# LSTM layer followed by a conditioned GRU layer with residual sum

A Trainium2 kernel in raw Bass, and a series of changes to it. Each change is traced through the code, then its result is given.

The kernel runs an LSTM over the sequence and, `LAG` = 3 steps behind it, a GRU whose input is the LSTM output plus `x`; the output adds the GRU state to that input. Every engine but sync walks its own `slot(t)` for `T + LAG` trips: PE does the matmuls, the scalar engine the tanh activations and the bias seeding of PSUM, the vector engine the gate arithmetic, gpsimd the sums `X1` and `Y`, and sync most loads and the stores. Biases are copied into PSUM banks that a zero matmul has opened, and later matmuls with `start=False` add to them; `lstm_ps`, `rh_ps` and `z_ps` each alternate between two banks. All order between engines comes from explicit counting semaphores, and an engine also waits on some of its own earlier instructions.

## The inputs

The reference program's inputs, by name, type and shape:

~~~text
x: float32 [32, 32, 128]
cond_1024: float32 [32, 128]
L0_cond_Wx: float32 [128, 512]
L0_cond_Wh: float32 [128, 512]
L0_cond_b: float32 [512]
L1_cond_W_z: float32 [128, 128]
L1_cond_U_z: float32 [128, 128]
L1_cond_C_z: float32 [128, 128]
L1_cond_b_z: float32 [128]
L1_cond_W_r: float32 [128, 128]
L1_cond_U_r: float32 [128, 128]
L1_cond_C_r: float32 [128, 128]
L1_cond_b_r: float32 [128]
L1_cond_W: float32 [128, 128]
L1_cond_U: float32 [128, 128]
L1_cond_C: float32 [128, 128]
L1_cond_b: float32 [128]
~~~

## The kernel

This version passes the check below.

~~~python
import concourse.bass as bass
from concourse import mybir
from contextlib import ExitStack
F32 = mybir.dt.float32
BF16 = mybir.dt.bfloat16
F16 = mybir.dt.float16
ALU = mybir.AluOpType
ACT = mybir.ActivationFunctionType
def lstm_then_gru_residual(nc, x, cond, Wx, Wh, b, W_z, U_z, C_z, b_z, W_r, U_r, C_r, b_r, W, U, C, b_h, out):
    N, T, D = x.shape
    P = 128
    assert D == P and Wx.shape[1] == 4 * P and T % 4 == 0 and 4 * N == P
    NG = 4
    L = NG * N
    TG = P // N
    Q = T // TG
    NP = T // 2
    LAG = 3
    TAIL = 512
    FILL = 128
    BUSY = 8
    x_groups = x.rearrange("b (q t) d -> q t b d", t=TG)
    out_groups = out.rearrange("b (q t) d -> q t b d", t=TG)
    ctx = ExitStack()
    with ctx:
        def sb(name, shape, dt=F32):
            return ctx.enter_context(nc.sbuf_tensor(name, shape, dt))
        def bank(name):
            return ctx.enter_context(nc.psum_tensor(name, [P, 512], F32))
        def sem(name):
            return ctx.enter_context(nc.semaphore(name))
        ident = sb("ident", [P, P])
        x_rows = sb("x_rows", [P, Q, D])
        cond_rows = sb("cond_rows", [N, D])
        X2 = sb("X2", [P, T * N])
        condT = sb("condT", [P, N])
        Wx_raw = sb("Wx_raw", [P, NG * P])
        Wh_raw = sb("Wh_raw", [P, NG * P])
        Wx_s = sb("Wx_s", [P, NG * P])
        condT_half = sb("condT_half", [P, N])
        Wh_part = sb("Wh_part", [P, 3, NG * P], BF16)
        Wh_left = sb("Wh_left", [P, 1, NG * P])
        gW_raw = sb("gW_raw", [P, 3, P])
        gU_raw = sb("gU_raw", [P, 3, P])
        gC = sb("gC", [P, 3, P])
        gW = sb("gW", [P, 3, P])
        gU = sb("gU", [P, 3, P])
        gb = sb("gb", [P, 3])
        V_rh = sb("V_rh", [P, 2, 2, N])
        V_z = sb("V_z", [P, 2, N])
        b_cols = sb("b_cols", [P, NG])
        b_wide = sb("b_wide", [P, TG, NG, N])
        gates = sb("gates", [P, 2, 5 * N])
        vu = sb("vu", [P, 2, 2 * N])
        th = sb("th", [P, 2, N])
        H = sb("H", [P, 4 * N])
        H_part = sb("H_part", [P, 2, 2, N], F16)
        X1 = sb("X1", [P, 4 * N])
        G = sb("G", [P, 4 * N])
        tr = sb("tr", [P, 2, N])
        tz = sb("tz", [P, 2, N])
        hh = sb("hh", [P, 2, N])
        RH = sb("RH", [P, 2, N])
        An = sb("An", [P, 2, N])
        Pz = sb("Pz", [P, 2, N])
        Y = sb("Y", [P, 4 * N])
        y_rows = sb("y_rows", [P, D])
        warm = sb("warm", [P, 1])
        busy = sb("busy", [P, P], BF16)
        lstm_ps = [bank("lstm_ps0"), bank("lstm_ps1")]
        rh_ps = [bank("rh_ps0"), bank("rh_ps1")]
        z_ps = [bank("z_ps0"), bank("z_ps1")]
        xT_ps = [rh_ps[0], z_ps[0], z_ps[1]]
        idle_ps = bank("idle_ps")
        XT_GROUPS = [(0, 1), (1, 4), (4, 8)]
        y_ps = bank("y_ps")
        cond_ps = y_ps
        x0_in = sem("x0_in")
        x_in = sem("x_in")
        cond_in = sem("cond_in")
        wx_in = sem("wx_in")
        wh_in = sem("wh_in")
        b_in = sem("b_in")
        gw_in = sem("gw_in")
        gu_in = sem("gu_in")
        gc_in = sem("gc_in")
        gb_in = sem("gb_in")
        ident_zero = sem("ident_zero")
        ident_ready = sem("ident_ready")
        opened = sem("opened")
        xT_ready = sem("xT_ready")
        condT_ps_ready = sem("condT_ps_ready")
        x2_ready = sem("x2_ready")
        condT_ready = sem("condT_ready")
        wx_ready = sem("wx_ready")
        wh_step = sem("wh_step")
        wh_left_ready = sem("wh_left_ready")
        wh_ready = sem("wh_ready")
        b_ready = sem("b_ready")
        gw_ready = sem("gw_ready")
        gu_ready = sem("gu_ready")
        v_ps_ready = sem("v_ps_ready")
        v_ready = sem("v_ready")
        lstm_seeded = sem("lstm_seeded")
        gru_seeded = sem("gru_seeded")
        warm_zero = sem("warm_zero")
        busy_zero = sem("busy_zero")
        c_ready = sem("c_ready")
        h_hi_ready = sem("h_hi_ready")
        h_ready = sem("h_ready")
        h_lo_ready = sem("h_lo_ready")
        g_ready = sem("g_ready")
        lstm_pre = sem("lstm_pre")
        gates_ready = sem("gates_ready")
        vu_ready = sem("vu_ready")
        th_ready = sem("th_ready")
        r_pre = sem("r_pre")
        z_pre = sem("z_pre")
        r_ready = sem("r_ready")
        z_ready = sem("z_ready")
        rh_ready = sem("rh_ready")
        hh_pre = sem("hh_pre")
        hh_ready = sem("hh_ready")
        pz_ready = sem("pz_ready")
        x1_ready = sem("x1_ready")
        x1_used = sem("x1_used")
        y_ready = sem("y_ready")
        yT_ready = sem("yT_ready")
        y_rows_ready = sem("y_rows_ready")
        out_done = sem("out_done")
        block = ctx.enter_context(nc.Block())
        def r_cols(g):
            return rh_ps[g // 2 % 2][:, g % 2 * 2 * N:g % 2 * 2 * N + N]
        def hh_cols(g):
            return rh_ps[g // 2 % 2][:, g % 2 * 2 * N + N:g % 2 * 2 * N + 2 * N]
        def z_cols(g):
            return z_ps[g // 2 % 2][:, g % 2 * N:g % 2 * N + N]
        def run_slots(slot):
            for t in range(T + LAG):
                slot(t)
        @block.sync
        def _(sp):
            sp.dma_start(x_rows[:, 0, :], x_groups[0]).then_inc(x0_in, 16)
            sp.dma_start(b_cols[:, :], b.rearrange("(g d) -> d g", g=NG), allow_slow_non_contiguous=True).then_inc(b_in, 16)
            sp.dma_start(Wh_raw[:, :], Wh).then_inc(wh_in, 16)
            for j in range(TG):
                sp.dma_start(x_rows[j * N:(j + 1) * N, 1:Q, :],
                             x.rearrange("b (q t) d -> t b q d", t=TG)[j, :, 1:Q, :]).then_inc(x_in, 16)
            for j, w in enumerate((C_r, C_z, C)):
                sp.dma_start(gC[:, j, :], w).then_inc(gc_in, 16)
            for j, w in enumerate((b_r, b_z, b_h)):
                sp.dma_start(gb[:, j:j + 1], w.rearrange("(d a) -> d a", a=1)).then_inc(gb_in, 16)
            for j, w in enumerate((W_r, W_z, W)):
                sp.dma_start(gW_raw[:, j, :], w).then_inc(gw_in, 16)
            for j, w in enumerate((U_r, U_z, U)):
                sp.dma_start(gU_raw[:, j, :], w).then_inc(gu_in, 16)
            with sp.Fori(0, Q) as q:
                sp.wait_ge(y_rows_ready, q + 1)
                sp.dma_start(out_groups[bass.ds(q, 1)], y_rows[:, :]).then_inc(out_done, 16)
            sp.wait_ge(out_done, 16 * Q)
        @block.gpsimd
        def _(pool):
            nc.gpsimd.memset(ident[:, :], 0.0).then_inc(ident_zero, 1)
            pool.wait_ge(ident_zero, 1)
            nc.gpsimd.affine_select(out=ident[:, :], in_=ident[:, :], compare_op=ALU.not_equal, fill=1.0,
                                    base=0, pattern=[[-1, P]], channel_multiplier=1).then_inc(ident_ready, 1)
            def slot(t):
                if t % 2 == 0 and 2 <= t <= T:
                    p = t // 2 - 1
                    pool.wait_ge(h_ready, 2 * p + 2)
                    if p in (0, 2, 8):
                        pool.wait_ge(x2_ready, 1 + (p > 0) + (p > 2))
                    if p >= 2:
                        pool.wait_ge(x1_used, p - 1)
                        pool.wait_ge(y_ready, p - 1)
                    c = 2 * p % 4 * N
                    nc.gpsimd.tensor_tensor(X1[:, c:c + 2 * N], X2[:, p * 2 * N:(p + 1) * 2 * N],
                                            H[:, c:c + 2 * N], ALU.add).then_inc(x1_ready, 1)
                if t % 2 == 0 and t >= 4:
                    p = t // 2 - 2
                    pool.wait_ge(g_ready, 2 * p + 3)
                    if p % 2 == 0 and p >= 2:
                        pool.wait_ge(yT_ready, p // 2)
                    c = 2 * p % 4 * N
                    nc.gpsimd.tensor_tensor(Y[:, c:c + 2 * N], X1[:, c:c + 2 * N], G[:, c:c + 2 * N],
                                            ALU.add).then_inc(y_ready, 1)
            run_slots(slot)
        @block.scalar
        def _(act):
            act.dma_start(Wx_raw[:, :], Wx).then_inc(wx_in, 16)
            act.dma_start(cond_rows[:, :], cond).then_inc(cond_in, 16)
            act.wait_ge(warm_zero, 1)
            nc.scalar.activation(warm[:, :], warm[:, :], ACT.Tanh)
            def seed_lstm(k):
                nc.scalar.copy(lstm_ps[k % 2][:, :], b_wide[:, :, :, :].rearrange("p t g n -> p (t g n)")
                               ).then_inc(lstm_seeded, 1)
            def seed_gru(p):
                nc.scalar.copy(rh_ps[p % 2][:, 0:4 * N], V_rh[:, :, :, :].rearrange("p t g n -> p (t g n)")
                               ).then_inc(gru_seeded, 1)
                nc.scalar.copy(z_ps[p % 2][:, 0:2 * N], V_z[:, :, :].rearrange("p t n -> p (t n)")
                               ).then_inc(gru_seeded, 1)
            act.wait_ge(b_ready, NG)
            act.wait_ge(opened, 2)
            seed_lstm(0)
            act.wait_ge(condT_ps_ready, 1)
            nc.scalar.mul(condT_half[:, :], cond_ps[:, 0:N], 0.5).then_inc(condT_ready, 1)
            nc.scalar.copy(condT[:, :], cond_ps[:, 0:N]).then_inc(condT_ready, 1)
            def x2_copy(i):
                a, e = XT_GROUPS[i]
                act.wait_ge(xT_ready, i + 1)
                nc.scalar.mul(X2[:, a * P:e * P], xT_ps[i][:, 0:(e - a) * P], 2.0).then_inc(x2_ready, 1)
            x2_copy(0)
            def wh_part(k, src, scale_ifo, scale_g):
                nc.scalar.mul(Wh_part[:, k, 0:3 * P], src[:, 0:3 * P], scale_ifo).then_inc(wh_step, 1)
                nc.scalar.mul(Wh_part[:, k, 3 * P:], src[:, 3 * P:], scale_g).then_inc(wh_step, 1)
            act.wait_ge(wh_in, 16)
            wh_part(0, Wh_raw, 0.25, 0.5)
            act.wait_ge(wh_left_ready, 2)
            wh_part(1, Wh_left[:, 0, :], 1.0, 1.0)
            def slot(t):
                g = t - LAG
                if t < T:
                    act.wait_ge(lstm_pre, t + 1)
                    nc.scalar.activation(gates[:, t % 2, 0:L], lstm_ps[t // TG % 2][:, t % TG * L:(t % TG + 1) * L],
                                         ACT.Tanh).then_inc(gates_ready, 1)
                if g >= 0:
                    act.wait_ge(r_pre, g + 1)
                    nc.scalar.activation(tr[:, g % 2, :], r_cols(g), ACT.Tanh).then_inc(r_ready, 1)
                    act.wait_ge(z_pre, g + 1)
                    nc.scalar.activation(tz[:, g % 2, :], z_cols(g), ACT.Tanh).then_inc(z_ready, 1)
                if t < T:
                    act.wait_ge(c_ready, t + 2)
                    nc.scalar.activation(th[:, t % 2, :], gates[:, (t + 1) % 2, L:L + N], ACT.Tanh,
                                         scale=0.5).then_inc(th_ready, 1)
                if g >= 0:
                    act.wait_ge(hh_pre, g + 1)
                    nc.scalar.activation(hh[:, g % 2, :], hh_cols(g), ACT.Tanh).then_inc(hh_ready, 1)
                if t < 2:
                    x2_copy(t + 1)
                if t == 0:
                    seed_lstm(1)
                if t == 1:
                    act.wait_ge(gw_in, 48)
                    nc.scalar.mul(gW[:, 0:2, :], gW_raw[:, 0:2, :], 0.25).then_inc(gw_ready, 1)
                    nc.scalar.mul(gW[:, 2, :], gW_raw[:, 2, :], 0.5).then_inc(gw_ready, 1)
                    act.wait_ge(v_ready, 3)
                    act.wait_ge(opened, 5)
                    seed_gru(0)
                if t == 2:
                    act.wait_ge(opened, 6)
                if t % 2 == 0 and 2 <= t < T:
                    if t >= 4:
                        act.wait_ge(hh_ready, t - 2)
                    seed_gru(t // 2)
                if t % TG == TG - 1 and t // TG + 2 < Q:
                    act.wait_ge(gates_ready, t + 1)
                    seed_lstm(t // TG + 2)
            run_slots(slot)
        @block.vector
        def _(dve):
            nc.vector.memset(busy[:, :], 0.0).then_inc(busy_zero, 1)
            nc.vector.memset(warm[:, :], 0.0).then_inc(warm_zero, 1)
            nc.vector.memset(gates[:, 0, L:L + N], 0.0).then_inc(c_ready, 1)
            nc.vector.memset(G[:, 3 * N:4 * N], 0.0).then_inc(g_ready, 1)
            def lstm_weights(dst, raw, arrived, ready):
                dve.wait_ge(arrived, 16)
                nc.vector.tensor_scalar(dst[:, 0:3 * P], raw[:, 0:3 * P], 0.25, None, ALU.mult).then_inc(ready, 1)
                nc.vector.tensor_scalar(dst[:, 3 * P:], raw[:, 3 * P:], 0.5, None, ALU.mult).then_inc(ready, 1)
            dve.wait_ge(b_in, 16)
            for g in range(NG):
                nc.vector.tensor_scalar(b_wide[:, :, g, :], b_cols[:, g:g + 1].rearrange("p (a b) -> p a b", a=1)
                                        .to_broadcast([P, TG, N]), 0.5 if g < 3 else 1.0, None,
                                        ALU.mult).then_inc(b_ready, 1)
            lstm_weights(Wx_s, Wx_raw, wx_in, wx_ready)
            def wh_split():
                dve.wait_ge(wh_step, 2)
                for c, e, f in ((0, 3 * P, 0.25), (3 * P, 4 * P, 0.5)):
                    nc.vector.scalar_tensor_tensor(out=Wh_left[:, 0, c:e], in0=Wh_raw[:, c:e], scalar=f,
                                                   in1=Wh_part[:, 0, c:e], op0=ALU.mult,
                                                   op1=ALU.subtract).then_inc(wh_left_ready, 1)
                dve.wait_ge(wh_step, 4)
                nc.vector.tensor_tensor(Wh_part[:, 2, :], Wh_left[:, 0, :], Wh_part[:, 1, :],
                                        ALU.subtract).then_inc(wh_ready, 1)
            wh_split()
            def v_setup():
                dve.wait_ge(gb_in, 48)
                dve.wait_ge(v_ps_ready, 1)
                for g, dst in enumerate((V_rh[:, :, 0, :], V_z[:, :, :], V_rh[:, :, 1, :])):
                    nc.vector.tensor_scalar(dst, cond_ps[:, 128 + g * N:128 + (g + 1) * N]
                                            .rearrange("p (a n) -> p a n", a=1).to_broadcast([P, 2, N]),
                                            gb[:, g:g + 1], 0.5 if g < 2 else 1.0,
                                            ALU.add, ALU.mult).then_inc(v_ready, 1)
            def stt(out_, in0, scalar, in1, op0, op1):
                return nc.vector.scalar_tensor_tensor(out=out_, in0=in0, scalar=scalar, in1=in1, op0=op0, op1=op1)
            def slot(t):
                g = t - LAG
                b_, gb_ = t % 2, g % 2
                hc, gc, gp = t % 4 * N, g % 4 * N, (g - 1) % 4 * N
                if t < T:
                    if t == 0:
                        dve.wait_ge(c_ready, 1)
                    dve.wait_ge(gates_ready, t + 1)
                    stt(vu[:, b_, :], gates[:, b_, 0:2 * N], 1.0, gates[:, b_, 3 * N:5 * N],
                        ALU.add, ALU.mult).then_inc(vu_ready, 1)
                if g >= 0:
                    dve.wait_ge(r_ready, g + 1)
                    stt(RH[:, gb_, :], tr[:, gb_, :], 1.0, G[:, gp:gp + N], ALU.add, ALU.mult).then_inc(rh_ready, 1)
                if t < T:
                    dve.wait_ge(vu_ready, t + 1)
                    stt(gates[:, 1 - b_, L:L + N], vu[:, b_, N:2 * N], 0.5, vu[:, b_, 0:N],
                        ALU.mult, ALU.add).then_inc(c_ready, 1)
                if g >= 0:
                    dve.wait_ge(z_ready, g + 1)
                    stt(An[:, gb_, :], tz[:, gb_, :], -1.0, G[:, gp:gp + N], ALU.add, ALU.mult)
                if t < T:
                    dve.wait_ge(th_ready, t + 1)
                    stt(H_part[:, b_, 0, :], gates[:, b_, 2 * N:3 * N], 1.0, th[:, b_, :],
                        ALU.add, ALU.mult).then_inc(h_hi_ready, 1)
                    stt(H[:, hc:hc + N], gates[:, b_, 2 * N:3 * N], 1.0, th[:, b_, :],
                        ALU.add, ALU.mult).then_inc(h_ready, 1)
                if g >= 0:
                    dve.wait_ge(hh_ready, g + 1)
                    stt(Pz[:, gb_, :], tz[:, gb_, :], 1.0, hh[:, gb_, :], ALU.add, ALU.mult).then_inc(pz_ready, 1)
                if t < T - 1:
                    dve.wait_ge(h_ready, t + 1)
                    nc.vector.tensor_tensor(H_part[:, b_, 1, :], H[:, hc:hc + N], H_part[:, b_, 0, :],
                                            ALU.subtract).then_inc(h_lo_ready, 1)
                if g >= 0:
                    dve.wait_ge(pz_ready, g + 1)
                    stt(G[:, gc:gc + N], An[:, gb_, :], -0.5, Pz[:, gb_, :], ALU.mult, ALU.add).then_inc(g_ready, 1)
                if t == 0:
                    v_setup()
                if t == 1:
                    dve.wait_ge(gu_in, 48)
                    nc.vector.tensor_scalar(gU[:, :, :], gU_raw[:, :, :], 0.25, None, ALU.mult).then_inc(gu_ready, 1)
                if t % TG == 3 and t >= 7:
                    y_out(t // TG - 1)
            def y_out(q):
                dve.wait_ge(yT_ready, q + 1)
                if q >= 1:
                    dve.wait_ge(out_done, 16 * q)
                nc.vector.tensor_scalar(y_rows[:, :], y_ps[:, 0:P], 0.5, None, ALU.mult).then_inc(y_rows_ready, 1)
            run_slots(slot)
            y_out(Q - 1)
        @block.tensor
        def _(pe):
            def mm(out_, lhsT, rhs):
                return nc.tensor.matmul(out_, lhsT, rhs, start=False, stop=False, skip_group_check=True)
            def x_transpose(i):
                a, e = XT_GROUPS[i]
                pe.wait_ge(x0_in if i == 0 else x_in, 16 if i == 0 else 16 * TG)
                for q in range(a, e):
                    last = nc.tensor.transpose(xT_ps[i][:, (q - a) * P:(q - a + 1) * P], x_rows[:, q, :], ident[:, :])
                last.then_inc(xT_ready, 1)
            def gate_cols(k, g):
                return lstm_ps[k % 2][:, :].rearrange("p (t w) -> p t w", t=TG)[:, :, g * N:(g + 1) * N]
            def lstm_x(k, g):
                mm(gate_cols(k, g), Wx_s[:, g * P:(g + 1) * P], X2[:, k * P:(k + 1) * P])
            def gru_x(p, j):
                a = 2 * p % 4 * N
                if j == 1:
                    dst = z_ps[p % 2][:, 0:2 * N]
                else:
                    dst = rh_ps[p % 2][:, 0:4 * N].rearrange("p (t w) -> p t w", t=2)[:, :, j // 2 * N:(j // 2 + 1) * N]
                return mm(dst, gW[:, j, :], X1[:, a:a + 2 * N])
            def zeros(bank_, cols=512):
                return nc.tensor.matmul(bank_[:, 0:cols], busy[:, :], busy[:, 0:1].to_broadcast([P, cols]),
                                        start=True, stop=True, skip_group_check=True)
            def keep_busy(n, cols=512):
                for _ in range(n):
                    zeros(idle_ps, cols)
            def open_bank(bank_):
                zeros(bank_).then_inc(opened, 1)
            pe.wait_ge(busy_zero, 1)
            open_bank(lstm_ps[0])
            open_bank(lstm_ps[1])
            keep_busy(BUSY)
            pe.wait_ge(ident_ready, 1)
            pe.wait_ge(cond_in, 16)
            nc.tensor.transpose(cond_ps[:, 0:N], cond_rows[:, :], ident[0:N, 0:N]).then_inc(condT_ps_ready, 1)
            x_transpose(0)
            keep_busy(2)
            pe.wait_ge(wx_ready, 2)
            pe.wait_ge(x2_ready, 1)
            pe.wait_ge(lstm_seeded, 1)
            for g in range(NG):
                lstm_x(0, g)
            pe.wait_ge(condT_ready, 2)
            pe.wait_ge(wh_in, 16)
            def recurrent(t, g, part, hpart):
                return mm(gate_cols(t // TG, g)[:, t % TG, :], Wh_part[:, part, g * P:(g + 1) * P],
                          H_part[:, (t - 1) % 2, hpart, :])
            def slot(t):
                k, s_ = t // TG, t % TG
                g = t - LAG
                if t == 0:
                    for gate in range(NG):
                        last = mm(gate_cols(0, gate)[:, 0, :], Wh_raw[:, gate * P:(gate + 1) * P],
                                  condT[:, :] if gate == 3 else condT_half[:, :])
                    last.then_inc(lstm_pre, 1)
                elif t < T:
                    if t == 1:
                        pe.wait_ge(wh_step, 4)
                        pe.wait_ge(wh_ready, 1)
                    pe.wait_ge(h_hi_ready, t)
                    for gate in range(NG):
                        for part in range(3):
                            recurrent(t, gate, part, 0)
                    pe.wait_ge(h_lo_ready, t)
                    for gate in range(NG):
                        for part in range(2):
                            last = recurrent(t, gate, part, 1)
                    last.then_inc(lstm_pre, 1)
                if t == 0:
                    x_transpose(1)
                    pe.wait_ge(gc_in, 48)
                    for j in range(3):
                        last = nc.tensor.matmul(cond_ps[:, 128 + j * N:128 + (j + 1) * N], gC[:, j, :], condT[:, :],
                                                start=(j == 0), stop=True, skip_group_check=True)
                    last.then_inc(v_ps_ready, 1)
                if t == 1:
                    x_transpose(2)
                if t == 0:
                    keep_busy(2)
                if t == 1:
                    pe.wait_ge(x2_ready, 2)
                    open_bank(rh_ps[0])
                    open_bank(rh_ps[1])
                    open_bank(z_ps[0])
                if t == 2:
                    pe.wait_ge(x2_ready, 3)
                    open_bank(z_ps[1])
                if g >= 0:
                    gp = (g - 1) % 4 * N
                    if g == 0:
                        pe.wait_ge(gu_ready, 1)
                    pe.wait_ge(g_ready, g + 1)
                    mm(r_cols(g), gU[:, 0, :], G[:, gp:gp + N]).then_inc(r_pre, 1)
                    mm(z_cols(g), gU[:, 1, :], G[:, gp:gp + N]).then_inc(z_pre, 1)
                if t % 2 == 0 and 2 <= t <= T:
                    p = t // 2 - 1
                    if p == 0:
                        pe.wait_ge(gw_ready, 2)
                    pe.wait_ge(gru_seeded, 2 * p + 2)
                    pe.wait_ge(x1_ready, p + 1)
                    gru_x(p, 0)
                    gru_x(p, 1)
                if s_ % 2 == 1 and k + 1 < Q:
                    if s_ == 1:
                        pe.wait_ge(lstm_seeded, k + 2)
                    lstm_x(k + 1, s_ - 1)
                    lstm_x(k + 1, s_)
                if g >= 0:
                    pe.wait_ge(rh_ready, g + 1)
                    mm(hh_cols(g), gU[:, 2, :], RH[:, g % 2, :]).then_inc(hh_pre, 1)
                if t % 2 == 0 and 2 <= t <= T:
                    gru_x(t // 2 - 1, 2).then_inc(x1_used, 1)
                if s_ == 3 and t >= 7:
                    y_transpose(k - 1)
                if t < T:
                    keep_busy(1, FILL)
                else:
                    keep_busy(1, TAIL)
            def y_transpose(q):
                pe.wait_ge(y_ready, 2 * q + 2)
                if q >= 1:
                    pe.wait_ge(y_rows_ready, q)
                nc.tensor.transpose(y_ps[:, 0:P], Y[:, :], ident[:, :]).then_inc(yT_ready, 1)
            run_slots(slot)
            y_transpose(Q - 1)
_INS = ['x', 'cond_1024', 'L0_cond_Wx', 'L0_cond_Wh', 'L0_cond_b',
        'L1_cond_W_z', 'L1_cond_U_z', 'L1_cond_C_z', 'L1_cond_b_z',
        'L1_cond_W_r', 'L1_cond_U_r', 'L1_cond_C_r', 'L1_cond_b_r',
        'L1_cond_W', 'L1_cond_U', 'L1_cond_C', 'L1_cond_b']
def kernel(**inputs):
    import numpy as _np
    import concourse.bacc as _bacc
    from concourse import mybir as _mybir
    from concourse.bass_utils import run_bass_kernel_spmd as _run
    nc = _bacc.Bacc("TRN2", target_bir_lowering=False, num_devices=1)
    arrays, args = {}, []
    for name in _INS:
        a = _np.ascontiguousarray(inputs[name])
        arrays[f"in_{name}_dram"] = a
        args.append(nc.dram_tensor(f"in_{name}_dram", a.shape, _mybir.dt.from_np(a.dtype), kind="ExternalInput").ap())
    args.append(nc.dram_tensor("out_0_dram", inputs["x"].shape, _mybir.dt.float32, kind="ExternalOutput").ap())
    lstm_then_gru_residual(nc, *args)
    r = _run(nc, [arrays], core_ids=[0])
    return r.results[0]["out_0_dram"]
~~~

## The check

Each version is built for the chip and then run in the instruction-level simulator with its race detector on. The run must end, and the outputs must be finite and agree with the reference within bounds. A version can fail by a data race (a PSUM bank conflict among them), a semaphore race, a deadlock, NaN or inf, wrong values, a read of memory that it has not written, or a refusal by the build. The simulator fills memory that was never written with NaN and refuses most reads of bytes that still belong to an earlier tile.

## Change 1, to the kernel above

~~~diff
--- before.py
+++ after.py
@@ -141,7 +141,6 @@
         @block.sync
         def _(sp):
             sp.dma_start(x_rows[:, 0, :], x_groups[0]).then_inc(x0_in, 16)
-            sp.dma_start(b_cols[:, :], b.rearrange("(g d) -> d g", g=NG), allow_slow_non_contiguous=True).then_inc(b_in, 16)
             sp.dma_start(Wh_raw[:, :], Wh).then_inc(wh_in, 16)
             for j in range(TG):
                 sp.dma_start(x_rows[j * N:(j + 1) * N, 1:Q, :],
@@ -164,6 +163,7 @@
             pool.wait_ge(ident_zero, 1)
             nc.gpsimd.affine_select(out=ident[:, :], in_=ident[:, :], compare_op=ALU.not_equal, fill=1.0,
                                     base=0, pattern=[[-1, P]], channel_multiplier=1).then_inc(ident_ready, 1)
+            pool.dma_start(b_cols[:, :], b.rearrange("(g d) -> d g", g=NG), allow_slow_non_contiguous=True).then_inc(b_in, 16)
             def slot(t):
                 if t % 2 == 0 and 2 <= t <= T:
                     p = t // 2 - 1
~~~

The edit moves the `dma_start` that loads `b_cols` from the sync engine's queue to gpsimd's, where it is issued after the `affine_select` on `ident`. Two things are to be checked: whether `pool` reaches that `dma_start` without waiting on anything that itself depends on `b_in`, and whether the vector engine's wait on `b_in` covers the whole load before `b_wide` is computed from `b_cols`.

Before the moved call `pool` runs the `memset` of `ident`, `pool.wait_ge(ident_zero, 1)` and the `affine_select`. The one wait is met by `pool`'s own `memset`, which increments `ident_zero`; neither instruction reads anything derived from `b_cols`. `ident_ready` is raised by the `affine_select`, ahead of the load, so PE's wait on `ident_ready` does not depend on the load. Sync has no wait on `b_in`, so its queue loses only a load. `pool` reaches the `dma_start` without a circle, and the call still carries `allow_slow_non_contiguous=True` for the step of 128.

`b_in` has this single DMA as its source, raising it by 16. The Trainium skill's page on DMA says that on the gpsimd path all 16 engines post one increment each after their data, and that only the full 16 means everything has landed. `dve.wait_ge(b_in, 16)` stands before the loop of four `tensor_scalar` that reads `b_cols`, and no other engine reads it. The four `b_ready` increments then meet `act.wait_ge(b_ready, NG)` before `seed_lstm(0)`, so the seeds hold the right biases.

Verdict: it passes the check.

Result: the version passed the check.

## Change 2, to the kernel above

~~~diff
--- before.py
+++ after.py
@@ -249,11 +249,8 @@
                 if t == 2:
                     act.wait_ge(opened, 6)
                 if t % 2 == 0 and 2 <= t < T:
-                    if t >= 4:
-                        act.wait_ge(hh_ready, t - 2)
                     seed_gru(t // 2)
                 if t % TG == TG - 1 and t // TG + 2 < Q:
-                    act.wait_ge(gates_ready, t + 1)
                     seed_lstm(t // TG + 2)
             run_slots(slot)
         @block.vector
~~~

The edit removes two waits of the scalar engine on its own semaphores: `hh_ready` before `seed_gru(t // 2)` and `gates_ready` before `seed_lstm(t // TG + 2)`. Two things are to be checked: whether the activation reading `hh_cols` is ordered before `seed_gru` overwrites that `rh_ps` bank, and whether the activation reading the last step of an `lstm_ps` bank is ordered before `seed_lstm` overwrites it.

In slot 4, `g` is 1 and `hh_cols(1)` is columns 96 to 127 of `rh_ps[0]`. The activation that reads them is followed directly by `seed_gru(2)`, whose first copy writes columns 0 to 127 of `rh_ps[2 % 2]`, the same bank. The engine's last wait is `hh_pre` 2, placed before the read. It reaches back through `rh_ready` 2 and `r_ready` 2 to the activation into `tr`, and no further. The Trainium skill's page on ScalarE says that back-to-back activations overlap, so queue order is no proof that the read is over. The write of `rh_ps[0]` is unordered against it. The second copy, into `z_ps[0]`, lacks cover against the `tz` read in the same way, but it comes later.

At `t` 3, `seed_lstm(2)` overwrites `lstm_ps[0]`, whose last step was read by the activation raising `gates_ready` to 4. Between them stands `act.wait_ge(c_ready, t + 2)`, count 5. That increment follows `vu_ready` 4, which follows `gates_ready` 4. This place stays ordered without the removed wait; the race is in slot 4.

Verdict: it fails with a data race.

Result: the version failed with a data race.

~~~text
RaceCondition: Single-core race (core 0)
WRITE(rh_ps0) without proper synchronization with prior op READ(rh_ps0) which is Activation instruction #37, but this WRITE is only synchronized with Activation instructions through #34.
Prior Instruction I-263 : ACT Activation wait:S[hh_pre]>=2 out=[dt.float32@hh_set+32:[[64, 128], [1, 32]]] in=[dt.float32@rh_ps0_set+96:[[512, 128], [1, 32]], 0, 1, 0] func=ActivationFunctionType.Tanh  update:S[hh_ready]++1
Current Instruction I-264 : ACT TensorCopy out=[dt.float32@rh_ps0_set:[[512, 128], [1, 128]]] in=[dt.float32@V_rh_set:[[128, 128], [1, 128]]]  update:S[gru_seeded]++1
~~~

## Change 3, on top of change 1

~~~diff
--- before.py
+++ after.py
@@ -135,12 +135,17 @@
             return rh_ps[g // 2 % 2][:, g % 2 * 2 * N + N:g % 2 * 2 * N + 2 * N]
         def z_cols(g):
             return z_ps[g // 2 % 2][:, g % 2 * N:g % 2 * N + N]
+        def b_over_group(g):
+            return b_cols[:, g:g + 1].rearrange("p (a b) -> p a b", a=1).to_broadcast([P, TG, N])
+        def gate_scale(g):
+            return 0.5 if g < 3 else 1.0
         def run_slots(slot):
             for t in range(T + LAG):
                 slot(t)
         @block.sync
         def _(sp):
             sp.dma_start(x_rows[:, 0, :], x_groups[0]).then_inc(x0_in, 16)
+            sp.dma_start(Wx_raw[:, :], Wx).then_inc(wx_in, 16)
             sp.dma_start(Wh_raw[:, :], Wh).then_inc(wh_in, 16)
             for j in range(TG):
                 sp.dma_start(x_rows[j * N:(j + 1) * N, 1:Q, :],
@@ -151,8 +156,6 @@
                 sp.dma_start(gb[:, j:j + 1], w.rearrange("(d a) -> d a", a=1)).then_inc(gb_in, 16)
             for j, w in enumerate((W_r, W_z, W)):
                 sp.dma_start(gW_raw[:, j, :], w).then_inc(gw_in, 16)
-            for j, w in enumerate((U_r, U_z, U)):
-                sp.dma_start(gU_raw[:, j, :], w).then_inc(gu_in, 16)
             with sp.Fori(0, Q) as q:
                 sp.wait_ge(y_rows_ready, q + 1)
                 sp.dma_start(out_groups[bass.ds(q, 1)], y_rows[:, :]).then_inc(out_done, 16)
@@ -163,7 +166,15 @@
             pool.wait_ge(ident_zero, 1)
             nc.gpsimd.affine_select(out=ident[:, :], in_=ident[:, :], compare_op=ALU.not_equal, fill=1.0,
                                     base=0, pattern=[[-1, P]], channel_multiplier=1).then_inc(ident_ready, 1)
-            pool.dma_start(b_cols[:, :], b.rearrange("(g d) -> d g", g=NG), allow_slow_non_contiguous=True).then_inc(b_in, 16)
+            for j, w in enumerate((U_r, U_z, U)):
+                pool.dma_start(gU_raw[:, j, :], w).then_inc(gu_in, 16)
+            pool.wait_ge(b_in, 16)
+            for g in range(NG):
+                nc.gpsimd.tensor_scalar(b_wide[:, :, g, :], b_over_group(g), gate_scale(g), None,
+                                        ALU.mult).then_inc(b_ready, 1)
+            pool.wait_ge(wh_step, 4)
+            nc.gpsimd.tensor_tensor(Wh_part[:, 2, 2 * P:], Wh_left[:, 0, 2 * P:], Wh_part[:, 1, 2 * P:],
+                                    ALU.subtract).then_inc(wh_ready, 1)
             def slot(t):
                 if t % 2 == 0 and 2 <= t <= T:
                     p = t // 2 - 1
~~~

The edit adds a `Wx_raw` load on sync, moves the `gU_raw` loads to gpsimd in place of its `b_cols` load, and has gpsimd compute `b_wide` and part of `Wh_part[:, 2, :]`. Two things are to be checked: whether a DMA fills `b_cols` and raises `b_in` to 16, and whether all writes of `Wx_raw`, `b_wide` and `Wh_part` are ordered against each other and their readers.

The version it starts from loads `b_cols` with one `dma_start` on `pool`, and the edit deletes that line. Sync gains only the `Wx_raw` load, so no line writes `b_cols` or raises `b_in`. `pool.wait_ge(b_in, 16)` and `dve.wait_ge(b_in, 16)` can never pass: a deadlock, which appears only once all other work has stopped. Both engines halt there, before the doubled writes of `b_wide` and of `Wh_part[:, 2, 2 * P:]`.

`Wx_raw` has two writers. `act.dma_start(Wx_raw[:, :], Wx).then_inc(wx_in, 16)` is the scalar engine's first line, and the new `sp.dma_start(Wx_raw[:, :], Wx)` is sync's second. Neither queue waits before its load, so both fill the same 128 rows together. The Trainium skill's page on DMA says that only a waited semaphore orders two DMAs, and that two in flight on one semaphore can complete a count between them. So `wx_in` at 16 would not prove that either copy is whole. This race between two writes of `Wx_raw` arises at the start of the run, ahead of the deadlock.

Verdict: it fails with a data race.

Result: the version failed with a data race.

~~~text
RaceCondition: Single-core race (core 0)
WRITE(Wx_raw) without proper synchronization with prior op WRITE(Wx_raw) that updates wx_in to 16, but this WRITE only waited on wx_in >= 0. Both are SDMA packets (numbered per (queue, engine) ring, over the whole run, in the order their producers registered them): prior is packets on HWDGE queue of Activation (qActDynamicHW) engines 0,1,2,3,4,5,6,7,8,9,10,11,12,13,14,15 (#0 on engine 0); current is packets on HWDGE queue of SP (qSPDynamicHW) engines 0,1,2,3,4,5,6,7,8,9,10,11,12,13,14,15 (#1 on engine 0): different DMA queues, and nothing but a waited semaphore orders packets across queues. Re [cut]
[cut]
~~~
